# Transformer layer: attention, gated feed-forward and a gated memory block

A Trainium2 kernel in raw Bass, and a series of changes to it. Each change is traced through the code, then its result is given.

Most fp32 matmul operands are split into a high and a low part, and the Tensor engine (PE) sums the cross products in PSUM. The attention loop runs `STEPS * BATCH` steps: `score_qk` runs `LEAD` steps ahead so that the Vector engine can take row maxima, and `score_kq` then forms scores with the maximum folded in through extra rows of `ring`, which the Scalar engine (ACT) exponentiates. Between scores, `shared_bank` passes layer-norm transposes, the next batch's projections, output projections and maximum transposes through the single PSUM bank `MB`. SP and ACT move split rows into `ring` by DMA, and the Pool engine makes low parts, divisions and deviations. Engines and DMAs are ordered by counted semaphores such as `lnT_ready`, `x_f`, `qk_f` and `ring_in`.

## The inputs

The reference program's inputs, by name, type and shape:

~~~text
L0_attn_a_x: float32 [4, 512, 256]
L0_attn_a_Wq: float32 [256, 256]
L0_attn_a_bq: float32 [256]
L0_attn_a_Wk: float32 [256, 256]
L0_attn_a_bk: float32 [256]
L0_attn_a_Wv: float32 [256, 256]
L0_attn_a_bv: float32 [256]
L0_attn_a_Wo: float32 [256, 256]
L0_attn_a_bo: float32 [256]
L0_attn_b_Wv: float32 [256, 256]
L0_attn_b_Wg: float32 [256, 256]
L0_attn_b_bg: float32 [256]
L0_attn_b_Wq: float32 [256, 256]
L0_attn_b_bq: float32 [256]
L0_attn_b_Wo: float32 [256, 256]
L0_ffn_W1: float32 [1024, 256]
L0_ffn_W2: float32 [256, 1024]
L0_ffn_W3: float32 [1024, 256]
~~~

## The kernel

This version passes the check below. Parts that the changes do not touch are left out, as marked.

~~~python
from contextlib import ExitStack
import concourse.bass as bass
from concourse import mybir
F32 = mybir.dt.float32
F32R = mybir.dt.float32r
ALU = mybir.AluOpType
ACT = mybir.ActivationFunctionType
AX = mybir.AxisListType
P = 128
BATCH, SEQ, D = 4, 512, 256
HEADS, HD = 16, 16
HID = 1024
TT = SEQ // P
KD = D // P
GROUPS = 4
GH = HEADS // GROUPS
PAIRS = HEADS // 2
FT = HID // P
STEPS = PAIRS * TT
LEAD = 13
LAST_GROUP = BATCH * GROUPS
LN_AT = (30, 0)
QK_AT = ((2, 4), (6, 8), (10, 12), (14, 16))
OUT_AT = ((18,), (22, 24))
V_AT = ((20,), (26, 28))
MAX_AT = 5
NORM_AT = (24, 19, 19)
STAT_AT = (18, 12, 12)
PLACE_AT = 29
SPLIT_AT = STEPS - LEAD
HALF = 64
KROWS, MROW = 3 * HD, 3 * HD
ROW_OF = ((0, 0, 1), (0, 1, 0))
LAG = 2
DMA = 16
EPS = 1e-5
DECAY = 0.95
HAD_AT = (4, 5, 6, 8)
FILL = 448
MSCALE = float((1.0 - DECAY) ** 0.5)
QI, KI = 0, 1
QDMAS = 6 * DMA
def build(nc, x, wq, wk, wv, wo, bqk_d, bv, bo, mv_, mg, mq, bgq_d, mo, w1, w2, w3, ident_d, had_d, out):
    ctx = ExitStack()
    with ctx:
        def sb(name, shape, dt=F32):
            return ctx.enter_context(nc.sbuf_tensor(name, shape, dt))
        def sem(name):
            return ctx.enter_context(nc.semaphore(name))
        X = sb("X", [P, BATCH * TT, D])
        XNs = sb("XNs", [P, TT, D])
# ... lines 52 to 55 left out
        PR = sb("PR", [P, 8, SEQ])
# ... lines 57 to 61 left out
        OT = sb("OT", [P, SEQ // 32, 32])
# ... lines 63 to 82 left out
        bst = sb("bst", [P, BATCH * TT, 6])
        mom = sb("mom", [P, BATCH * TT, 2])
        veps = sb("veps", [P, BATCH * TT])
        rstd = sb("rstd", [P, BATCH * TT])
        eps = sb("eps", [P, BATCH * TT])
        mhalf = sb("mhalf", [P, BATCH * TT])
        decay = sb("decay", [P, 1])
        spare = sb("spare", [P, 1])
        PS = ctx.enter_context(nc.psum_tensor("PS", [P, 8, SEQ], F32))
        KQ0, QK0 = 0, 3
        QK_BANK, V_BANK, HAD_BANK = (2, 6, 7, 0), (1, 2), (0, 1, 2, 6)
        OB, MB = PS[:, 6, :], PS[:, 7, :]
        wscr = nc.dram_tensor("weight_scratch", [3, P, KD * HID], F32, kind="Internal").ap()
        W_UP, W_LIN, W_MEM = range(3)
        def parts(slot):
            v = ring[:, :, :, :, :].rearrange("p u q a n -> p (u q a n)")
            n = KD * HID
            return v[:, 2 * slot * n:(2 * slot + 1) * n], v[:, (2 * slot + 1) * n:(2 * slot + 2) * n]
        def quarter(slot, i):
            return tuple(v[:, i * SEQ:(i + 1) * SEQ] for v in parts(slot))
        x_in = [sem(f"x_in{b}") for b in range(BATCH)]
        first_in = [sem(f"first_in{t}") for t in range(TT)]
        first_xns, wq_in, wk_in = (sem(n) for n in ("first_xns", "wq_in", "wk_in"))
        wv_in, wo_in, bias_in, ident_in, const_in, w2_in, ones_in = (
            sem(n) for n in ("wv_in", "wo_in", "bias_in", "ident_in", "const_in", "w2_in", "ones_in"))
# ... lines 108 to 131 left out
        def rows(qk, n_part, blk):
            return [slice(HALF * blk + i, HALF * blk + KROWS, 3) for i, p in enumerate(ROW_OF[qk]) if p == n_part]
        def by_half(v, raw):
            if raw:
                return v.rearrange("p (c k b) -> p c b k", b=2, k=HALF)
            return v.rearrange("p k (c n) -> p (k c) n", n=P).rearrange("p c (b k) -> p c b k", b=2)
        def split_tile(b, n, part):
            t, more = ((qh, AOh), (ql, AOl))[part]
            return more[:, n % 2, :] if b == 0 and n > 1 else t[:, n % 2, :]
        def ring_rows(b, n, part):
            mt, qk = n // 2, n % 2
            return [(ring[r, b % 2, qk, 4 * mt:4 * mt + 4, :].bitcast(F32),
                     split_tile(b, n, part)[HALF * blk:HALF * blk + HALF, :].bitcast(F32))
                    for blk in range(2) for r in rows(qk, part, blk)]
        def hadamard_part(j):
            return X[:, 2 * TT + 2 * j:2 * TT + 2 * j + 2, :].rearrange("p t n -> p (t n)")
        block = ctx.enter_context(nc.Block())
        @block.sync
        def _(sp):
            xv = x.rearrange("b (t p) d -> b p t d", p=P)
            for t in range(2):
                sp.dma_start(X[:, t, :], xv[0, :, t, :]).then_inc(first_in[t], DMA)
            sp.dma_start(qf[:, 0, :].rearrange("p (k n) -> p k n", k=KD),
                         wq.rearrange("(k p) n -> p k n", p=P)).then_inc(wq_in, DMA)
            sp.dma_start(ident[:, :], ident_d).then_inc(ident_in, DMA)
            sp.wait_ge(wq_in, DMA)
            sp.dma_start(had[:, :], had_d).then_inc(w2_in, DMA)
            sp.dma_start(PR[:, 0:4, :].rearrange("p a (u n) -> p (a u) n", n=D),
                         w2.rearrange("(f p) n -> p f n", p=P)).then_inc(w2_in, DMA)
            sp.wait_ge(one_done, 1)
            for u in range(2):
                for blk in range(2):
                    r = HALF * blk + MROW
                    sp.dma_start(ring[r:r + 2, u, KI, :, :].bitcast(F32),
                                 AOf[0:2, :].unsqueeze(1).broadcast_to([2, PAIRS, SEQ])).then_inc(ones_in, DMA)
            sp.dma_start(X[:, TT:2 * TT, :], xv[1, :, :, :]).then_inc(x_in[1], DMA)
            sp.dma_start(bvt[:, :], bv.partition_broadcast(P)).then_inc(const_in, DMA)
            sp.dma_start(bot[:, :], bo.partition_broadcast(P)).then_inc(const_in, DMA)
            sp.dma_start(bgq[:, :], bgq_d).then_inc(const_in, DMA)
            def ring_load(b, n):
                for part in range(2):
                    sp.wait_ge((qk_hi, qk_lo)[part], 4 * b + n + 1)
                    for args in ring_rows(b, n, part):
                        sp.dma_start(*args).then_inc(ring_in[n], DMA)
            def max_rows(S):
                b, g = S // GROUPS, S % GROUPS
                sp.wait_ge(mt_ready, S + 1)
                for blk in range(2):
                    r = HALF * blk + MROW
                    sp.dma_start(ring[r:r + 2, b % 2, QI, 2 * g:2 * g + 2, :].bitcast(F32),
                                 mT[16 * blk:16 * blk + 16, :]).then_inc(mrow_in, DMA)
            def weights_in(w):
                sp.wait_ge(scr_w[w], (4 if w == W_MEM else 1) * DMA)
                sp.dma_start(parts(w)[1].bitcast(F32), wscr[w, :, :]).then_inc(w_in[w], DMA)
            def layout(w, j, k, src):
                sp.dma_start(wscr[w, :, j * SEQ:(j + k) * SEQ].rearrange("p (k n) -> p k n", k=KD),
                             src.rearrange("(k p) n -> p k n", p=P)).then_inc(scr_w[w], DMA)
            ring_load(0, 0)
            for n in range(2):
                sp.wait_ge(ring_in[n], QDMAS)
            ring_load(0, 2)
            ring_load(0, 3)
            max_rows(0)
            for b in range(BATCH):
                for s in range(STEPS):
                    if b == 0 and s == 0:
                        layout(W_UP, 0, 4, w1)
                        layout(W_LIN, 0, 4, w3)
                    if b == 0 and s == 9:
                        sp.wait_ge(w2l_done, FT // 2)
                        for c in range(2, BATCH):
                            sp.dma_start(X[:, c * TT:(c + 1) * TT, :], xv[c, :, :, :]).then_inc(x_in[c], DMA)
                    if b == BATCH - 1 and s == 0:
                        sp.wait_ge(st_ready, 2 * STEPS * b)
                        weights_in(W_UP)
                        weights_in(W_LIN)
                    if s % 8 == MAX_AT:
                        S = (STEPS * b + s + LEAD) // 8 - 1
                        if S < LAST_GROUP:
                            max_rows(S)
                    if b == 0 and s == 24:
                        for j, src in enumerate((mv_, mg, mq, mo)):
                            layout(W_MEM, j, 1, src)
                    if b < BATCH - 1:
                        for n in range(4):
                            if s == QK_AT[n][-1] + 2:
                                ring_load(b + 1, n)
            sp.wait_ge(st_ready, 2 * STEPS * BATCH)
            weights_in(W_MEM)
            ov = out.rearrange("b (t p) d -> b p t d", p=P)
            for c in range(BATCH):
                for half in range(2):
                    sp.wait_ge(x_done, 2 * (3 * BATCH + c) + half + 1)
                    sp.dma_start(ov[c, :, 2 * half:2 * half + 2, :], X[:, c * TT + 2 * half:c * TT + 2 * half + 2, :])\
                        .then_inc(out_done, DMA)
            sp.wait_ge(out_done, 2 * DMA * BATCH)
        @block.tensor
        def _(pe):
            def mm(dst, lhsT, rhs, start, stop):
                return nc.tensor.matmul(dst, lhsT, rhs, start=start, stop=stop, skip_group_check=True)
            def split_mm(dst, pairs, start=True, stop=True):
                n = 3 * len(pairs)
                ops = [(l, r) for ll, lh, rl, rh in pairs for l, r in ((ll, rh), (lh, rl), (lh, rh))]
                for i, (l, r) in enumerate(ops):
                    last = mm(dst, l, r, start and i == 0, stop and i == n - 1)
                return last
            def ln_transpose(dt, bank):
                for t in range(TT):
                    last = nc.tensor.transpose(bank[:, t * P:(t + 1) * P], XNs[:, t, dt * P:(dt + 1) * P], ident[:, :])
                last.then_inc(lnT_ready, 1)
            def xt(par, kt):
                return xTl[:, par, kt, :], xTh[:, par, kt, :]
            def project_qk(b, n, part, bank=MB):
                w, m = n % 2, n // 2 * P
                ops = [(1, 1, 0), (0, 1, 0), (0, 0, 0), (1, 1, 1), (0, 1, 1), (0, 0, 1)]
                if b == 0:
                    ops = [(1, 1, 0), (0, 1, 0), (1, 1, 1), (0, 1, 1), (0, 0, 0), (0, 0, 1)]
                for i in part:
                    lo, r, kt = ops[i]
                    if n == 0 and lo:
                        pe.wait_ge(x_hi, 2 * b + kt + 1)
                    if n == 0 and not r:
                        pe.wait_ge(x_lo, 2 * b + kt + 1)
                    lhsT = (WAl if lo else WAh)[:, w, kt, m:m + P]
                    last = mm(bank, lhsT, xt(0, kt)[r], i == 0, i == 5)
                if 5 in part:
                    last.then_inc(qk_ready, 1)
            def project_v(b, half, part, bank=MB):
                ops = [(t, kt, l, w) for t in range(2) for kt in range(KD) for l, w in ((0, WAh), (1, WAl), (1, WAh))]
                for i in range(6 * part, 6 * part + 6):
                    t, kt, l, w = ops[i]
                    tok = (2 * half + t) * P
                    last = mm(bank[:, t * D:(t + 1) * D], xt(0, kt)[l][:, tok:tok + P], w[:, 2, kt, :],
                              i % 6 == 0, i % 6 == 5)
                if part == 1:
                    last.then_inc(v_ready, 1)
            def out_projection(half, part, bank=MB):
                for t in range(2):
                    ts = slice((2 * half + t) * P, (2 * half + t + 1) * P)
                    last = split_mm(bank[:, t * D:(t + 1) * D],
                                    [(AOl[:, 2 + part, ts], AOh[:, 2 + part, ts], WOl[:, part, :], WOh[:, part, :])],
                                    part == 0 and t == 0, part == 1)
                if part == 1:
                    last.then_inc(wo_ready, 1)
            def score_qk(U, h):
                b, p, t = U // STEPS, U % STEPS // TT, U % TT
                i, blk = 2 * U + h, 1 - h
                r = HALF * blk
                mm(PS[:, QK0 + i % 3, :], ring[r:r + KROWS, b % 2, QI, p, t * P:(t + 1) * P],
                   ring[r:r + KROWS, b % 2, KI, p, :], True, True).then_inc(s1_ready, 1)
            def score_kq(K, h):
                b, S, i = K // STEPS, K // 8, K % 8
                kt, p = i // 2, 2 * (S % GROUPS) + i % 2
                j, r = 2 * K + h, HALF * h
                mm(PS[:, KQ0 + j % 3, :], ring[r:r + MROW + 2, b % 2, KI, p, kt * P:(kt + 1) * P],
                   ring[r:r + MROW + 2, b % 2, QI, p, :], True, True).then_inc(st_ready, 1)
            def wait_qk(U, h):
                if U % 16 == 0 and h == 0:
                    b, mt = U // STEPS, U % STEPS // 16
                    pe.wait_ge(ring_in[2 * mt], QDMAS * (b + 1))
                    pe.wait_ge(ring_in[2 * mt + 1], QDMAS * (b + 1))
                if 2 * U + h >= 3:
                    pe.wait_ge(max_done, 2 * U + h - 2)
            def wait_kq(K, h):
                if K % 8 == 0 and h == 0:
                    pe.wait_ge(mrow_in, 2 * DMA * (K // 8 + 1))
                if K == 0 and h == 0:
                    pe.wait_ge(ones_in, 4 * DMA)
                if 2 * K + h >= 3:
                    pe.wait_ge(exp_done, 2 * K + h - 2)
            def weigh_values(a):
                S, kt = a // 4, a % 4
                g = S % GROUPS
                pe.wait_ge(exp_done, 4 * a + 4)
                if kt == 0:
                    pe.wait_ge(vp_ready, S + 1)
                    if S:
                        pe.wait_ge(ot_done, S)
                for j in range(GH):
                    last = mm(OB[32 * j:32 * j + 32, :], Vp[:, kt, GH * g + j, :], PR[:, (4 * a + j) % 8, :],
                              kt == 0, kt == TT - 1)
                last.then_inc(av_done, 1)
            def keep_busy(count, bank, n):
                for _ in range(count):
                    mm(bank[:, 0:n], AOf[:, 0:P], AOf[:, 0:n], True, True)
# ... lines 317 to 319 left out
            for t in range(TT):
                pe.wait_ge(first_xns, t + 1)
                for dt in range(KD):
                    last = nc.tensor.transpose(PS[:, dt, t * P:(t + 1) * P], XNs[:, t, dt * P:(dt + 1) * P], ident[:, :])
# ... lines 324 to 326 left out
                    keep_busy(1, MB, P)
            keep_busy(1, MB, SEQ)
            for n in range(4):
                if n < 2:
                    pe.wait_ge(wlo_done, n + 1)
                project_qk(0, n, range(6), PS[:, QK_BANK[n], :])
            pe.wait_ge(wlo_done, 3)
            for half in range(2):
                if half:
                    pe.wait_ge(qk_lo, 1)
                for part in range(2):
                    project_v(0, half, part, PS[:, V_BANK[half], :])
            keep_busy(6, PS[:, 5, :], SEQ)
            pe.wait_ge(qk_hi, 4)
            pe.wait_ge(qk_lo, 4)
            for U in range(LEAD):
                for h in range(2):
                    wait_qk(U, h)
                    score_qk(U, h)
                if U == 4:
                    pe.wait_ge(fly_done, 3)
                    pe.wait_ge(v_copied, 2)
                if U in HAD_AT:
                    j = HAD_AT.index(U)
                    mm(PS[:, HAD_BANK[j], :], had[:, :], PR[:, 4 + j, :], True, True).then_inc(had_ready, 1)
                elif U < 8:
                    keep_busy(1, MB, FILL)
                elif U == LEAD - 2:
                    pe.wait_ge(xns_ready, 1)
                    pe.wait_ge(mt_ready, 1)
                    ln_transpose(0, MB)
                else:
                    pe.wait_ge(w2h_done, 3)
                    keep_busy(1, PS[:, 2, :], FILL)
                if U == 8:
                    pe.wait_ge(ml_done, 1)
                    nc.tensor.transpose(MB[0:32, 0:P], ms[:, :, :, :].rearrange("p a b k -> p (a b k)"), ident[:, :])\
                        .then_inc(mps_ready, 1)
            pe.wait_ge(w2h_done, FT // 2)
            def shared_bank(K, b, s):
                more, turned = b < BATCH - 1, K + LEAD
                if s == LN_AT[0] and more:
                    pe.wait_ge(xns_ready, b + 2)
                    pe.wait_ge(mt_ready, turned // 8)
                    ln_transpose(0, MB)
                if s == LN_AT[1]:
                    pe.wait_ge(x_f, 2 * b + 1)
                    ln_transpose(1, MB)
                if s % 8 == MAX_AT:
                    S = turned // 8 - 1
                    if S < LAST_GROUP:
                        pe.wait_ge(ml_done, S + 1)
                        pe.wait_ge(mt_ready, S)
                        if s // 8 == 0 and more:
                            pe.wait_ge(qk_f, 4 * b + 1)
                        elif s // 8 == 0:
                            pe.wait_ge(x_f, 2 * (b + 1))
                        elif s // 8 == 1 and more:
                            pe.wait_ge(qk_f, 4 * b + 3)
                        elif s // 8 == 2 and more:
                            pe.wait_ge(v_copied, 2 * (b + 1) + 1)
                        elif s // 8 == 2:
                            pe.wait_ge(x_done, 2 * b - 1)
                        elif more:
                            pe.wait_ge(v_copied, 2 * (b + 2))
                        nc.tensor.transpose(MB[0:32, 0:P], ms[:, :, :, :].rearrange("p a b k -> p (a b k)"),
                                            ident[:, :]).then_inc(mps_ready, 1)
                for n in range(4):
                    if s in QK_AT[n] and more:
                        if s == QK_AT[n][0]:
                            if n == 0:
                                pe.wait_ge(x_f, 2 * (b + 1))
                            elif n == 2:
                                pe.wait_ge(qk_f, 4 * b + 2)
                            else:
                                pe.wait_ge(mt_ready, turned // 8)
                        i = 3 * QK_AT[n].index(s)
                        project_qk(b + 1, n, range(i, i + 3))
                if s == OUT_AT[0][0] and b:
                    pe.wait_ge(aol_done, 2 * b)
                    if more:
                        pe.wait_ge(qk_f, 4 * b + 4)
                    else:
                        pe.wait_ge(mt_ready, turned // 8)
                    for part in range(2):
                        out_projection(0, part)
                if s in OUT_AT[1] and b:
                    if s == OUT_AT[1][0]:
                        pe.wait_ge(mt_ready, turned // 8)
                    out_projection(1, OUT_AT[1].index(s))
                if s == V_AT[0][0] and more:
                    if b:
                        pe.wait_ge(x_done, 2 * b - 1)
                    else:
                        pe.wait_ge(qk_f, 4)
                    for part in range(2):
                        project_v(b + 1, 0, part)
                if s in V_AT[1] and more:
                    if s == V_AT[1][0] and b:
                        pe.wait_ge(x_done, 2 * b)
                    elif s == V_AT[1][0]:
                        pe.wait_ge(mt_ready, turned // 8)
                    project_v(b + 1, 1, V_AT[1].index(s))
            for K in range(STEPS * BATCH):
                b, s = K // STEPS, K % STEPS
                for h in range(2):
                    wait_kq(K, h)
                    if K + LEAD < STEPS * BATCH:
                        wait_qk(K + LEAD, h)
                    score_kq(K, h)
                    if K + LEAD < STEPS * BATCH:
# ... lines 438 to 442 left out
            def attention_out():
                pe.wait_ge(aol_done, 2 * BATCH)
                for half in range(2):
                    for part in range(2):
                        out_projection(half, part, PS[:, 6 + half, :])
            def ffn_chunk(n, f0, par, last, left=None, left_at=0):
                w1h, w1l = (v.rearrange("p (k n) -> p k n", k=KD) for v in parts(W_UP))
                w3h, w3l = (v.rearrange("p (k n) -> p k n", k=KD) for v in parts(W_LIN))
                def down(f):
                    if f == 0:
                        pe.wait_ge(x_done, 2 * (n + BATCH) - 2 * (n == 0))
                    pe.wait_ge(hl_done, FT * f0 + f + 1)
                    for t in range(TT):
                        ts = slice(t * P, (t + 1) * P)
                        last_ = split_mm(PS[:, 4 + t // 2, t % 2 * D:(t % 2 + 1) * D],
                                         [(AOl[:, f % 4, ts], AOh[:, f % 4, ts], W2l[:, f, :], W2h[:, f, :])],
                                         f == 0 and t % 2 == 0, f == FT - 1)
                        if f == FT - 1 and t % 2:
                            last_.then_inc(y_ready, 1)
                pe.wait_ge(x_hi, 2 * (n + BATCH + 1))
                for f in range(FT):
# ... lines 464 to 485 left out
                    if f == 4 and not last:
                        pe.wait_ge(xns_ready, n + BATCH + 1)
                        if n == 0:
                            pe.wait_ge(x_done, 2 * BATCH)
                        ln_transpose(0, PS[:, 6, :])
                        ln_transpose(1, PS[:, 7, :])
# ... lines 492 to 496 left out
                def products(par, m, w, x_lo_part, x_hi_part, ready=None):
                    ms_ = slice(m * P, (m + 1) * P)
                    ops = [(wt[:, w, k, ms_], xTh[:, par, k, :]) for k in range(KD) for wt in (wl, wh)] * x_hi_part
                    ops += [(wh[:, w, k, ms_], xTl[:, par, k, :]) for k in range(KD)] * x_lo_part
                    for i, (l, r) in enumerate(ops):
                        last = mm(PS[:, 3 * m + w, :], l, r, i == 0 and x_hi_part, i == len(ops) - 1 and x_lo_part)
                    if ready:
                        last.then_inc(ready, 1)
                def load_out(c, m):
                    pe.wait_ge(ll_done, KD * c + m + 1)
                    for t in range(TT):
                        ts = slice(t * P, (t + 1) * P)
                        last = split_mm(PS[:, 6 + t // 2, t % 2 * D:(t % 2 + 1) * D],
                                        [(AOl[:, m, ts], AOh[:, m, ts], wl[:, 3, m, :], wh[:, 3, m, :])],
                                        m == 0 and t % 2 == 0, m == KD - 1)
                        if m == KD - 1 and t % 2:
                            last.then_inc(y_ready, 1)
# ... lines 514 to 537 left out
            pe.wait_ge(w2l_done, FT // 2)
            pe.wait_ge(max_done, 2 * STEPS * BATCH)
            for c in range(BATCH):
                ffn_chunk(c, c, c % 2, False, attention_out if c == 0 else None, 1)
# ... lines 542 to 546 left out
        def _(act):
            def hi(dst, src, scale=1.0):
                return nc.scalar.activation(dst, src, ACT.Copy, scale=scale)
            def ln_evacuate(L, dt, bank):
                act.wait_ge(lnT_ready, 2 * L + dt + 1)
                act.wait_ge(x_lo, 2 * L - 1 + dt)
                hi(xf[:, dt, :], bank).then_inc(x_f, 1)
            def ln_hi(L, dt, par):
                act.wait_ge(x_f, 2 * (L - 1) + dt + 1)
                hi(xTh[:, par, dt, :], xf[:, dt, :]).then_inc(x_hi, 1)
            def qk_evacuate(b, n):
                act.wait_ge(qk_ready, 4 * b + n + 1)
                act.wait_ge(qk_lo, 4 * b + n - 1)
                nc.scalar.activation(qf[:, n % 2, :], MB, ACT.Identity, bias=bqk[:, n:n + 1]).then_inc(qk_f, 1)
            def qk_split(b, n):
                act.wait_ge(qk_f, 4 * (b - 1) + n + 1)
                act.wait_ge(ring_in[(n + 2) % 4], QDMAS * (b + (n > 1)))
                hi(qh[:, n % 2, :], qf[:, n % 2, :]).then_inc(qk_hi, 1)
            def v_evacuate(b, half, bank=MB):
                act.wait_ge(v_ready, 2 * b + half + 1)
                if b:
                    act.wait_ge(vp_ready, 4 * b)
                hi(vst[:, 2 * half:2 * half + 2, :].rearrange("p t n -> p (t n)"), bank).then_inc(v_copied, 1)
            def max_evacuate(S):
                act.wait_ge(mps_ready, S + 1)
                if S:
                    act.wait_ge(mrow_in, 2 * DMA * S)
                hi(mT[:, :], MB[0:32, 0:P]).then_inc(mt_ready, 1)
            for t in range(2, TT):
                act.dma_start(X[:, t, :], x.rearrange("b (t p) d -> b p t d", p=P)[0, :, t, :])\
# ... lines 577 to 584 left out
            for i in range(2):
                act.wait_ge((wq_in, wk_in)[i], DMA)
                hi(by_half(WAh[:, i, :, :], False), by_half(qf[:, i, :], True)).then_inc(whi_done, 1)
            act.wait_ge(wv_in, DMA)
# ... lines 589 to 593 left out
            for n in range(4):
# ... lines 595 to 597 left out
                if n == 1:
                    for part, ready in ((0, qk_hi), (1, qk_lo)):
                        act.wait_ge(ready, 2)
                        for args in ring_rows(0, 1, part):
                            act.dma_start(*args).then_inc(ring_in[1], DMA)
            for half in range(2):
                v_evacuate(0, half, PS[:, V_BANK[half], :])
            for n in range(2):
                act.wait_ge(ring_in[n], QDMAS)
            for e in range(2):
                for j in range(GH):
# ... lines 609 to 618 left out
                    .then_inc(w2h_done, 1)
            act.wait_ge(wo_in, 8 * DMA)
            hi(WOh[:, :, :].rearrange("p g n -> p (g n)"), OT[:, :, :].rearrange("p a c -> p (a c)")).then_inc(whi_done, 1)
            ln_evacuate(1, 0, MB)
            ln_hi(1, 0, 0)
            for K in range(STEPS * BATCH):
                b, s = K // STEPS, K % STEPS
                for blk in range(2):
                    j = 2 * K + blk
                    act.wait_ge(st_ready, j + 1)
                    if blk == 0 and K % 2 == 0 and K >= 4:
                        act.wait_ge(av_done, K // 2 - 1)
                    nc.scalar.activation(PR[:, j % 8, :], PS[:, KQ0 + j % 3, :], ACT.Exp, scale=HD ** -0.5)\
                        .then_inc(exp_done, 1)
                if s == LN_AT[0] and b < BATCH - 1:
                    ln_evacuate(b + 2, 0, MB)
                if s == LN_AT[1]:
                    ln_evacuate(b + 1, 1, MB)
                if s % 8 == MAX_AT and (K + LEAD) // 8 - 1 < LAST_GROUP:
                    max_evacuate((K + LEAD) // 8 - 1)
                if b < BATCH - 1:
                    for n in range(4):
                        if s == QK_AT[n][-1]:
                            qk_evacuate(b + 1, n)
                    for half in range(2):
# ... lines 644 to 663 left out
            def ffn_chunk(n, f0, par, last):
                for f in range(FT):
                    act.wait_ge(g_ready, FT * f0 + f + 1)
                    nc.scalar.activation(PR[:, f % 2, :], PS[:, f % 2, :], ACT.Silu).then_inc(sg_done, 1)
                    act.wait_ge(hf_done, FT * f0 + f + 1)
                    if n == 0 and f == 2:
                        act.wait_ge(wo_ready, 2 * BATCH)
                    hi(AOh[:, f % 4, :], PR[:, 2 + f % 2, :]).then_inc(hh_done, 1)
                    if f == 5 and not last:
                        for dt in range(KD):
                            ln_evacuate(n + BATCH + 1, dt, PS[:, 6 + dt, :])
                            ln_hi(n + BATCH + 1, dt, 1 - par)
            def mem_chunk(n, par):
                c0 = n - BATCH
                def sigmoid(dst, bank, bias, ready, m, done):
                    act.wait_ge(ready, KD * c0 + m + 1)
                    nc.scalar.activation(dst, bank, ACT.Sigmoid, bias=bias).then_inc(done, 1)
                def gate(m):
                    sigmoid(PR[:, m, :], PS[:, 3 * m + 1, :], bgq[:, m:m + 1], bg_ready, m, bsg_done)
                def query(m):
                    sigmoid(PR[:, 2 + m, :], PS[:, 3 * m + 2, :], bgq[:, 2 + m:3 + m], bq_ready, m, bsq_done)
                def load_hi(m):
                    act.wait_ge(load_done, KD * c0 + m + 1)
                    hi(AOh[:, m, :], PR[:, 4 + m, :]).then_inc(lh_done, 1)
                gate(0)
                query(0)
# ... lines 690 to 696 left out
                load_hi(1)
            act.wait_ge(const_in, 3 * DMA)
            for c in range(BATCH):
                ffn_chunk(c, c, c % 2, False)
# ... lines 701 to 705 left out
        def _(dve):
            def pause():
                nc.vector.memset(spare[:, :], 0.0)
            def tile_statistics(x_tile, column):
                return nc.vector.bn_stats(bst[:, column, :], X[:, x_tile, :])
            def moments(n0, count, n):
                dve.wait_ge(bst_done, n)
                pause()
                for t in range(count):
                    last = nc.vector.bn_aggr(mom[:, n0 + t, :], bst[:, n0 + t, :])
                last.then_inc(mom_done, 1)
            def statistics(X0, n0, count, n):
                for t in range(count):
                    last = tile_statistics(X0 + t, n0 + t)
                last.then_inc(bst_done, 1)
                moments(n0, count, n)
            def normalise_tile(x_tile, column, t):
                return nc.vector.tensor_scalar(XNs[:, t, :], X[:, x_tile, :], mom[:, column:column + 1, 0],
                                               rstd[:, column:column + 1], ALU.subtract, ALU.mult)
            def normalise(X0, n0, L):
                if L:
                    dve.wait_ge(lnT_ready, 2 * L)
                for t in range(TT):
                    last = normalise_tile(X0 + t, n0 + t, t)
                last.then_inc(xns_ready, 1)
            def lo(dst, src, h):
                return nc.vector.tensor_tensor(dst, src, h.bitcast(F32), ALU.subtract)
            def row_max(U, h):
                S, p, t = U // 8, U // TT % 2, U % TT
                i, blk = 2 * U + h, 1 - h
                dve.wait_ge(s1_ready, i + 1)
                if U % 8 == 0 and h == 0 and S >= 2:
                    dve.wait_ge(ml_done, S - 1)
                nc.vector.tensor_reduce(mxr[:, S % 2, blk, TT * p + t:TT * p + t + 1], PS[:, QK0 + i % 3, :], AX.X,
                                        ALU.max, negate=True).then_inc(max_done, 1)
            nc.vector.memset(AOf[:, :], 1.0).then_inc(one_done, 1)
            nc.vector.memset(OTn[:, :, :], 0.0).then_inc(zero_done, 1)
            nc.vector.memset(decay[:, :], DECAY)
            for t in range(TT):
                dve.wait_ge(first_in[t], DMA)
                last = tile_statistics(t, t)
            last.then_inc(bst_done, 1)
            moments(0, TT, 1)
            for i in range(2):
                dve.wait_ge(whi_done, i + 1)
                lo(by_half(WAl[:, i, :, :], False), by_half(qf[:, i, :], True), by_half(WAh[:, i, :, :], False))\
                    .then_inc(wlo_done, 1)
                if i == 0:
                    dve.wait_ge(rstd_done, 1)
                    for t in range(TT):
                        normalise_tile(t, t, t).then_inc(first_xns, 1)
            for dt in range(KD):
                dve.wait_ge(x_hi, dt + 1)
                lo(xTl[:, 0, dt, :], PS[:, dt, :], xTh[:, 0, dt, :]).then_inc(x_lo, 1)
            dve.wait_ge(whi_done, 3)
            lo(WAl[:, 2, :, :].rearrange("p k n -> p (k n)"), xf[:, 0, :],
               WAh[:, 2, :, :].rearrange("p k n -> p (k n)")).then_inc(wlo_done, 1)
            dve.wait_ge(bias_in, 2 * DMA)
            for n in range(4):
                if n == 2:
                    dve.wait_ge(x_in[1], DMA)
                    statistics(TT, TT, TT, 2)
                dve.wait_ge(qk_hi, n + 1)
# ... lines 769 to 774 left out
            def transpose_out(S):
                dve.wait_ge(av_done, 4 * S + 4)
                if S:
                    dve.wait_ge(otn_done, S)
                else:
                    dve.wait_ge(wol_done, 1)
                nc.vector.transpose(OT[:, :, :].rearrange("p a c -> p (a c)"), OB).then_inc(ot_done, 1)
            def reciprocal_sum(S):
                dve.wait_ge(ot_done, S + 1)
                nc.vector.reciprocal(rec[:, :], OT[:, :, HD]).then_inc(rec_done, 1)
            def transpose_back(S):
                dve.wait_ge(otn_done, S + 1)
                if S > 1:
                    dve.wait_ge(aol_done, S // 2)
                nc.vector.transpose(AOf[:, :], OTn[:, :, :].rearrange("p a c -> p (a c)")).then_inc(aof_ready, 1)
            def add_attention(b, half, bank=MB):
                dve.wait_ge(wo_ready, 2 * b + half + 1)
                dve.wait_ge(bo_added, b + 1)
                v = X[:, TT * b + 2 * half:TT * b + 2 * half + 2, :].rearrange("p t n -> p (t n)")
                nc.vector.tensor_tensor(v, v, bank, ALU.add).then_inc(x_done, 1)
            def w_split_hi(w, i):
                if i == 0:
                    dve.wait_ge(w_in[w], DMA)
                h, raw = quarter(w, i)
                nc.vector.tensor_copy(h, raw.bitcast(F32)).then_inc(lhi_done, 1)
            for K in range(STEPS * BATCH):
# ... lines 801 to 808 left out
                S = K // 8 - 1
# ... lines 810 to 818 left out
                if b < BATCH - 1 and STAT_AT[b] <= s < STAT_AT[b] + 4:
                    t, c = s - STAT_AT[b], (b + 2) % BATCH
                    if t == 0 and c:
                        dve.wait_ge(x_in[c], DMA)
                    elif t == 0:
                        dve.wait_ge(x_done, 2)
                    done = tile_statistics(TT * c + t, TT * c + t)
                    if t == 3:
# ... lines 827 to 831 left out
            S = LAST_GROUP - 1
# ... lines 833 to 835 left out
            def prepare(n, X0):
                statistics(X0, 0, TT, n + 6)
            def ffn_chunk(n, f0, c4, X0, last, split_mem=False, prepared=False):
                for f in range(FT):
# ... lines 840 to 843 left out
                    dve.wait_ge(hh_done, FT * f0 + f + 1)
                    lo(AOl[:, f % 4, :], PR[:, 2 + f % 2, :], AOh[:, f % 4, :]).then_inc(hl_done, 1)
                    if f == 1 and n == 0:
                        for half in range(2):
                            add_attention(BATCH - 1, half, PS[:, 6 + half, :])
                    if f == 1 and not last and not prepared:
                        dve.wait_ge(x_done, 2 * (n + BATCH) - 2 * (n == 0))
                        pause()
                        prepare(n, X0)
                    if f == 3 and not last:
                        dve.wait_ge(rstd_done, n + 6)
                        normalise(X0, 0, n + BATCH + 1)
                    if split_mem and f == 5:
# ... lines 857 to 863 left out
            def add_output(n, c4, bank):
                for half in range(2):
                    dve.wait_ge(y_ready, 2 * n + half + 1)
                    v = X[:, c4 + 2 * half:c4 + 2 * half + 2, :].rearrange("p t n -> p (t n)")
                    nc.vector.tensor_tensor(v, v, PS[:, bank + half, :], ALU.add).then_inc(x_done, 1)
# ... lines 869 to 903 left out
            def reciprocal_deviation(n0, count, n):
                pool.wait_ge(mom_done, n)
                nc.gpsimd.tensor_tensor(veps[:, n0:n0 + count], mom[:, n0:n0 + count, 1], eps[:, n0:n0 + count], ALU.add)\
                    .then_inc(veps_done, 1)
                pool.wait_ge(veps_done, n)
                nc.gpsimd.tensor_tensor(rstd[:, n0:n0 + count], veps[:, n0:n0 + count], mhalf[:, n0:n0 + count], ALU.pow)\
                    .then_inc(rstd_done, 1)
            def lo(dst, src, h):
                return nc.gpsimd.tensor_tensor(dst, src, h.bitcast(F32), ALU.subtract)
            def normalise_tile(x_tile, column, t):
                return nc.gpsimd.tensor_scalar(XNs[:, t, :], X[:, x_tile, :], mom[:, column:column + 1, 0],
                                               rstd[:, column:column + 1], ALU.subtract, ALU.mult)
            def x_lo_part(L, dt, par):
                pool.wait_ge(x_hi, 2 * L + dt + 1)
                lo(xTl[:, par, dt, :], xf[:, dt, :], xTh[:, par, dt, :]).then_inc(x_lo, 1)
            def qk_lo_part(b, n):
                pool.wait_ge(qk_hi, 4 * b + n + 1)
                lo(ql[:, n % 2, :], qf[:, n % 2, :], qh[:, n % 2, :]).then_inc(qk_lo, 1)
            def split_max(S):
                pool.wait_ge(max_done, 16 * (S + 1))
                if S:
                    pool.wait_ge(mps_ready, S)
                m = mxr[:, S % 2, :, :]
                nc.gpsimd.tensor_copy(ms[:, :, 0, :].bitcast(F32R), m).then_inc(mh_done, 1)
                pool.wait_ge(mh_done, S + 1)
                nc.gpsimd.tensor_tensor(ms[:, :, 1, :].bitcast(F32R), m, ms[:, :, 0, :], ALU.subtract).then_inc(ml_done, 1)
            def place_values(b, g):
                pool.wait_ge(v_copied, 2 * b + 2)
                if b:
                    pool.wait_ge(av_done, 16 * b + 4 * g - 12)
                cs = slice(g * GH * HD, (g + 1) * GH * HD)
                nc.gpsimd.tensor_tensor(Vp[:, :, GH * g:GH * (g + 1), 0:HD],
                                        vst[:, :, cs].rearrange("p t (h c) -> p t h c", c=HD),
                                        bvt[:, cs].rearrange("p (h c) -> p h c", c=HD).unsqueeze(1)
                                        .broadcast_to([P, TT, GH, HD]), ALU.add).then_inc(vp_ready, 1)
            def divide(S):
                pool.wait_ge(rec_done, S + 1)
                if S > 1 and S % 2 == 0:
                    pool.wait_ge(aof_ready, S // 2)
                c = HD * (S % 2)
                nc.gpsimd.tensor_tensor(OTn[:, :, c:c + HD], OT[:, :, 0:HD],
                                        rec[:, :].unsqueeze(2).broadcast_to([P, SEQ // 32, HD]), ALU.mult)\
                    .then_inc(otn_done, 1)
            def output_lo(n):
                pool.wait_ge(aoh_done, n)
                lo(AOl[:, 2 + (n - 1) % 2, :], AOf[:, :], AOh[:, 2 + (n - 1) % 2, :]).then_inc(aol_done, 1)
            def add_bo(b):
                pool.wait_ge(*((xns_ready, b) if b else (first_xns, TT)))
                v = X[:, TT * b:TT * (b + 1), :]
                nc.gpsimd.tensor_tensor(v, v, bot[:, :].unsqueeze(1).broadcast_to([P, TT, D]), ALU.add).then_inc(bo_added, 1)
# ... lines 954 to 1031 left out
            def prepare(n, par):
                reciprocal_deviation(0, TT, n + 6)
                for dt in range(KD):
                    x_lo_part(n + BATCH + 1, dt, 1 - par)
            for n in range(3 * BATCH - 1):
                prepare(n, n % 2)
def kernel(**inputs):
# ... lines 1039 to 1059 left out
    args = {k: nc.dram_tensor(f"in_{k}", v.shape, mb.dt.from_np(v.dtype), kind="ExternalInput").ap()
            for k, v in arrays.items()}
    args["out"] = nc.dram_tensor("out_0", [BATCH, SEQ, D], F32, kind="ExternalOutput").ap()
# ... lines 1063 to 1066 left out
~~~

## The check

Each version is built for the chip and then run in the instruction-level simulator with its race detector on. The run must end, and the outputs must be finite and agree with the reference within bounds. A version can fail by a data race (a PSUM bank conflict among them), a semaphore race, a deadlock, NaN or inf, wrong values, a read of memory that it has not written, or a refusal by the build. The simulator fills memory that was never written with NaN and refuses most reads of bytes that still belong to an earlier tile.

## Change 1, to the kernel above

~~~diff
--- before.py
+++ after.py
@@ -36,7 +36,7 @@
 EPS = 1e-5
 DECAY = 0.95
 HAD_AT = (4, 5, 6, 8)
-FILL = 448
+FILL = 384
 MSCALE = float((1.0 - DECAY) ** 0.5)
 QI, KI = 0, 1
 QDMAS = 6 * DMA
@@ -154,20 +154,19 @@
             sp.dma_start(qf[:, 0, :].rearrange("p (k n) -> p k n", k=KD),
                          wq.rearrange("(k p) n -> p k n", p=P)).then_inc(wq_in, DMA)
             sp.dma_start(ident[:, :], ident_d).then_inc(ident_in, DMA)
-            sp.wait_ge(wq_in, DMA)
-            sp.dma_start(had[:, :], had_d).then_inc(w2_in, DMA)
             sp.dma_start(PR[:, 0:4, :].rearrange("p a (u n) -> p (a u) n", n=D),
                          w2.rearrange("(f p) n -> p f n", p=P)).then_inc(w2_in, DMA)
+            sp.dma_start(had[:, :], had_d).then_inc(w2_in, DMA)
+            sp.dma_start(X[:, TT:2 * TT, :], xv[1, :, :, :]).then_inc(x_in[1], DMA)
+            sp.dma_start(bvt[:, :], bv.partition_broadcast(P)).then_inc(const_in, DMA)
+            sp.dma_start(bot[:, :], bo.partition_broadcast(P)).then_inc(const_in, DMA)
+            sp.dma_start(bgq[:, :], bgq_d).then_inc(const_in, DMA)
             sp.wait_ge(one_done, 1)
             for u in range(2):
                 for blk in range(2):
                     r = HALF * blk + MROW
                     sp.dma_start(ring[r:r + 2, u, KI, :, :].bitcast(F32),
                                  AOf[0:2, :].unsqueeze(1).broadcast_to([2, PAIRS, SEQ])).then_inc(ones_in, DMA)
-            sp.dma_start(X[:, TT:2 * TT, :], xv[1, :, :, :]).then_inc(x_in[1], DMA)
-            sp.dma_start(bvt[:, :], bv.partition_broadcast(P)).then_inc(const_in, DMA)
-            sp.dma_start(bot[:, :], bo.partition_broadcast(P)).then_inc(const_in, DMA)
-            sp.dma_start(bgq[:, :], bgq_d).then_inc(const_in, DMA)
             def ring_load(b, n):
                 for part in range(2):
                     sp.wait_ge((qk_hi, qk_lo)[part], 4 * b + n + 1)
@@ -336,7 +335,9 @@
                     pe.wait_ge(qk_lo, 1)
                 for part in range(2):
                     project_v(0, half, part, PS[:, V_BANK[half], :])
-            keep_busy(6, PS[:, 5, :], SEQ)
+            for n, landed, count in ((0, 4, 2), (0, 6, 2), (1, 4, 1)):
+                pe.wait_ge(ring_in[n], landed * DMA)
+                keep_busy(count, PS[:, 5, :], SEQ)
             pe.wait_ge(qk_hi, 4)
             pe.wait_ge(qk_lo, 4)
             for U in range(LEAD):
@@ -746,14 +747,13 @@
                 last = tile_statistics(t, t)
             last.then_inc(bst_done, 1)
             moments(0, TT, 1)
+            dve.wait_ge(rstd_done, 1)
+            for t in range(TT):
+                normalise_tile(t, t, t).then_inc(first_xns, 1)
             for i in range(2):
                 dve.wait_ge(whi_done, i + 1)
                 lo(by_half(WAl[:, i, :, :], False), by_half(qf[:, i, :], True), by_half(WAh[:, i, :, :], False))\
                     .then_inc(wlo_done, 1)
-                if i == 0:
-                    dve.wait_ge(rstd_done, 1)
-                    for t in range(TT):
-                        normalise_tile(t, t, t).then_inc(first_xns, 1)
             for dt in range(KD):
                 dve.wait_ge(x_hi, dt + 1)
                 lo(xTl[:, 0, dt, :], PS[:, dt, :], xTh[:, 0, dt, :]).then_inc(x_lo, 1)
~~~

The change cuts FILL, issues the SP loads of w2, had, X and the constants earlier, normalises before the weight low parts on the Vector engine, and spreads five keep_busy matmuls over three ring_in waits. Two things are to be checked: whether each ring_in count waited for stands for one definite set of landed DMAs, and whether normalise_tile's wait on rstd_done is met ahead of the wlo_done work.

`ring_load(0, 0)` waits for `qk_hi` 1 and issues the part 0 rows, then waits for `qk_lo` 1 and issues the part 1 rows. `ROW_OF[0]` is `(0, 0, 1)` and there are two blocks, so that is four DMAs and then two, each adding 16 to `ring_in[0]`. SP waits on `ring_in` only after all six are out.

The DMA page of the Trainium skill states that completion is not FIFO per issuing engine. The entry `(0, 4, 2)` waits for 64: the four part 0 loads meet it, and so do two of them with both part 1 loads. The count names no definite set, which is a semaphore race. `(1, 4, 1)` repeats the fault on ACT's four and two DMAs, later in PE's order; `(0, 6, 2)` needs all six. A chip's data would not suffer: `keep_busy` reads `AOf`, and `wait_qk` asks for `QDMAS` before scores read `ring`.

`moments(0, TT, 1)` raises `mom_done` just before the moved wait, and `reciprocal_deviation` waits only on `mom_done` and `veps_done`, so nothing in that function needs `wlo_done`; Pool's lines ahead of its first call are left out.

Verdict: it fails with a semaphore race.

Result: the version failed with a semaphore race.

~~~text
SemaphoreRace: PE (I-355) waits for semaphore $146 ring_in0 >= 64, which can be met by SP (I-68) (incremented it to 16), SP (I-69) (incremented it to 32), SP (I-70) (incremented it to 48), SP (I-71) (incremented it to 64) and also by SP (I-70) (incremented it to 48), SP (I-71) (incremented it to 64), SP (I-73) (incremented it to 80), SP (I-74) (incremented it to 96): on hardware the wait may pass after either.
~~~

## Change 2, to the kernel above

~~~diff
--- before.py
+++ after.py
@@ -36,7 +36,7 @@
 EPS = 1e-5
 DECAY = 0.95
 HAD_AT = (4, 5, 6, 8)
-FILL = 448
+FILL = 384
 MSCALE = float((1.0 - DECAY) ** 0.5)
 QI, KI = 0, 1
 QDMAS = 6 * DMA
@@ -154,20 +154,19 @@
             sp.dma_start(qf[:, 0, :].rearrange("p (k n) -> p k n", k=KD),
                          wq.rearrange("(k p) n -> p k n", p=P)).then_inc(wq_in, DMA)
             sp.dma_start(ident[:, :], ident_d).then_inc(ident_in, DMA)
-            sp.wait_ge(wq_in, DMA)
-            sp.dma_start(had[:, :], had_d).then_inc(w2_in, DMA)
             sp.dma_start(PR[:, 0:4, :].rearrange("p a (u n) -> p (a u) n", n=D),
                          w2.rearrange("(f p) n -> p f n", p=P)).then_inc(w2_in, DMA)
+            sp.dma_start(had[:, :], had_d).then_inc(w2_in, DMA)
+            sp.dma_start(X[:, TT:2 * TT, :], xv[1, :, :, :]).then_inc(x_in[1], DMA)
+            sp.dma_start(bvt[:, :], bv.partition_broadcast(P)).then_inc(const_in, DMA)
+            sp.dma_start(bot[:, :], bo.partition_broadcast(P)).then_inc(const_in, DMA)
+            sp.dma_start(bgq[:, :], bgq_d).then_inc(const_in, DMA)
             sp.wait_ge(one_done, 1)
             for u in range(2):
                 for blk in range(2):
                     r = HALF * blk + MROW
                     sp.dma_start(ring[r:r + 2, u, KI, :, :].bitcast(F32),
                                  AOf[0:2, :].unsqueeze(1).broadcast_to([2, PAIRS, SEQ])).then_inc(ones_in, DMA)
-            sp.dma_start(X[:, TT:2 * TT, :], xv[1, :, :, :]).then_inc(x_in[1], DMA)
-            sp.dma_start(bvt[:, :], bv.partition_broadcast(P)).then_inc(const_in, DMA)
-            sp.dma_start(bot[:, :], bo.partition_broadcast(P)).then_inc(const_in, DMA)
-            sp.dma_start(bgq[:, :], bgq_d).then_inc(const_in, DMA)
             def ring_load(b, n):
                 for part in range(2):
                     sp.wait_ge((qk_hi, qk_lo)[part], 4 * b + n + 1)
@@ -336,7 +335,9 @@
                     pe.wait_ge(qk_lo, 1)
                 for part in range(2):
                     project_v(0, half, part, PS[:, V_BANK[half], :])
-            keep_busy(6, PS[:, 5, :], SEQ)
+            keep_busy(2, PS[:, 5, :], SEQ)
+            pe.wait_ge(ring_in[0], QDMAS)
+            keep_busy(3, PS[:, 5, :], SEQ)
             pe.wait_ge(qk_hi, 4)
             pe.wait_ge(qk_lo, 4)
             for U in range(LEAD):
@@ -746,14 +747,13 @@
                 last = tile_statistics(t, t)
             last.then_inc(bst_done, 1)
             moments(0, TT, 1)
+            dve.wait_ge(rstd_done, 1)
+            for t in range(TT):
+                normalise_tile(t, t, t).then_inc(first_xns, 1)
             for i in range(2):
                 dve.wait_ge(whi_done, i + 1)
                 lo(by_half(WAl[:, i, :, :], False), by_half(qf[:, i, :], True), by_half(WAh[:, i, :, :], False))\
                     .then_inc(wlo_done, 1)
-                if i == 0:
-                    dve.wait_ge(rstd_done, 1)
-                    for t in range(TT):
-                        normalise_tile(t, t, t).then_inc(first_xns, 1)
             for dt in range(KD):
                 dve.wait_ge(x_hi, dt + 1)
                 lo(xTl[:, 0, dt, :], PS[:, dt, :], xTh[:, 0, dt, :]).then_inc(x_lo, 1)
~~~

The change cuts FILL, reorders the early SP loads without the wq_in wait, moves the first normalise_tile loop ahead of the WAl subtractions, and splits keep_busy around a ring_in[0] wait. Two things are to be checked: whether ring_in[0] reaches QDMAS without needing later Tensor engine work, and whether every reader of the reordered loads still waits for a w2_in, x_in[1] or const_in count that covers its data.

`ring_load(0, 0)` adds six times 16 to `ring_in[0]`, which is `QDMAS`, 96, after `qk_hi` 1 and `qk_lo` 1. All four `project_qk(0, n, ...)` calls stand ahead of the new wait. Behind it, the starting kernel already reached `wait_qk(0, 0)` with the same `ring_in[0]` count before its first score. Only three `keep_busy` matmuls move behind the wait, and they carry no increment. The next increments come from `ring_load(1, 0)`, after SP's own `ring_in` waits, so 96 means exactly these six DMAs.

The reordered loads keep their totals: 32 on `w2_in`, 16 on `x_in[1]`, 48 on `const_in`. The `had` and `w2` transfers were already issued back to back, so swapping them changes nothing that a count proves. `statistics(TT, TT, TT, 2)` still follows `dve.wait_ge(x_in[1], DMA)`, and ACT waits for `3 * DMA`; the Pool engine's waits ahead of `bvt` and `bot` are in lines left out, but the change touches none of them, and the three `const_in` loads keep their order and count. The dropped `wq_in` wait was on SP's own load into `qf`, and `one_done` comes from the Vector engine's first memset, of `AOf`; neither guarded these destinations. `normalise_tile` still follows `rstd_done` 1, and `reciprocal_deviation`, which raises it, waits for nothing that the moved loop now precedes.

Verdict: it passes the check.

Result: the version passed the check.

## Change 3, on top of change 2

~~~diff
--- before.py
+++ after.py
@@ -19,6 +19,8 @@
 STEPS = PAIRS * TT
 LEAD = 13
 LAST_GROUP = BATCH * GROUPS
+TAIL = 2 * (STEPS * BATCH - LEAD)
+TAIL_BANKS = (2, 4, 5, 3, 0, 1)
 LN_AT = (30, 0)
 QK_AT = ((2, 4), (6, 8), (10, 12), (14, 16))
 OUT_AT = ((18,), (22, 24))
@@ -92,6 +94,8 @@
         KQ0, QK0 = 0, 3
         QK_BANK, V_BANK, HAD_BANK = (2, 6, 7, 0), (1, 2), (0, 1, 2, 6)
         OB, MB = PS[:, 6, :], PS[:, 7, :]
+        def kq_bank(j):
+            return KQ0 + j % 3 if j < TAIL else TAIL_BANKS[(j - TAIL) % 6]
         wscr = nc.dram_tensor("weight_scratch", [3, P, KD * HID], F32, kind="Internal").ap()
         W_UP, W_LIN, W_MEM = range(3)
         def parts(slot):
@@ -282,7 +286,7 @@
                 b, S, i = K // STEPS, K // 8, K % 8
                 kt, p = i // 2, 2 * (S % GROUPS) + i % 2
                 j, r = 2 * K + h, HALF * h
-                mm(PS[:, KQ0 + j % 3, :], ring[r:r + MROW + 2, b % 2, KI, p, kt * P:(kt + 1) * P],
+                mm(PS[:, kq_bank(j), :], ring[r:r + MROW + 2, b % 2, KI, p, kt * P:(kt + 1) * P],
                    ring[r:r + MROW + 2, b % 2, QI, p, :], True, True).then_inc(st_ready, 1)
             def wait_qk(U, h):
                 if U % 16 == 0 and h == 0:
@@ -296,8 +300,13 @@
                     pe.wait_ge(mrow_in, 2 * DMA * (K // 8 + 1))
                 if K == 0 and h == 0:
                     pe.wait_ge(ones_in, 4 * DMA)
-                if 2 * K + h >= 3:
-                    pe.wait_ge(exp_done, 2 * K + h - 2)
+                j = 2 * K + h
+                if TAIL < j < TAIL + 4:
+                    pe.wait_ge(max_done, 2 * STEPS * BATCH - 3 + j - TAIL)
+                elif j > TAIL:
+                    pe.wait_ge(exp_done, j - 5)
+                elif j >= 3:
+                    pe.wait_ge(exp_done, j - 2)
             def weigh_values(a):
                 S, kt = a // 4, a % 4
                 g = S % GROUPS
@@ -352,10 +361,6 @@
                     mm(PS[:, HAD_BANK[j], :], had[:, :], PR[:, 4 + j, :], True, True).then_inc(had_ready, 1)
                 elif U < 8:
                     keep_busy(1, MB, FILL)
-                elif U == LEAD - 2:
-                    pe.wait_ge(xns_ready, 1)
-                    pe.wait_ge(mt_ready, 1)
-                    ln_transpose(0, MB)
                 else:
                     pe.wait_ge(w2h_done, 3)
                     keep_busy(1, PS[:, 2, :], FILL)
@@ -366,28 +371,29 @@
             pe.wait_ge(w2h_done, FT // 2)
             def shared_bank(K, b, s):
                 more, turned = b < BATCH - 1, K + LEAD
-                if s == LN_AT[0] and more:
-                    pe.wait_ge(xns_ready, b + 2)
-                    pe.wait_ge(mt_ready, turned // 8)
-                    ln_transpose(0, MB)
-                if s == LN_AT[1]:
-                    pe.wait_ge(x_f, 2 * b + 1)
-                    ln_transpose(1, MB)
+                for dt in range(KD):
+                    if s == LN_AT[dt]:
+                        pe.wait_ge(xns_ready, b + 1)
+                        if dt == 0:
+                            pe.wait_ge(mt_ready, min(GROUPS * b + 1, LAST_GROUP))
+                        else:
+                            pe.wait_ge(x_f, 2 * b + 1)
+                        ln_transpose(dt, MB)
                 if s % 8 == MAX_AT:
                     S = turned // 8 - 1
                     if S < LAST_GROUP:
                         pe.wait_ge(ml_done, S + 1)
                         pe.wait_ge(mt_ready, S)
-                        if s // 8 == 0 and more:
-                            pe.wait_ge(qk_f, 4 * b + 1)
-                        elif s // 8 == 0:
+                        if s // 8 == 0:
                             pe.wait_ge(x_f, 2 * (b + 1))
                         elif s // 8 == 1 and more:
-                            pe.wait_ge(qk_f, 4 * b + 3)
+                            pe.wait_ge(qk_f, 4 * b + 2)
+                        elif s // 8 == 1:
+                            pe.wait_ge(x_done, 2 * b - 1)
                         elif s // 8 == 2 and more:
-                            pe.wait_ge(v_copied, 2 * (b + 1) + 1)
+                            pe.wait_ge(qk_f, 4 * b + 4)
                         elif s // 8 == 2:
-                            pe.wait_ge(x_done, 2 * b - 1)
+                            pe.wait_ge(x_done, 2 * b)
                         elif more:
                             pe.wait_ge(v_copied, 2 * (b + 2))
                         nc.tensor.transpose(MB[0:32, 0:P], ms[:, :, :, :].rearrange("p a b k -> p (a b k)"),
@@ -629,7 +635,7 @@
                     act.wait_ge(st_ready, j + 1)
                     if blk == 0 and K % 2 == 0 and K >= 4:
                         act.wait_ge(av_done, K // 2 - 1)
-                    nc.scalar.activation(PR[:, j % 8, :], PS[:, KQ0 + j % 3, :], ACT.Exp, scale=HD ** -0.5)\
+                    nc.scalar.activation(PR[:, j % 8, :], PS[:, kq_bank(j), :], ACT.Exp, scale=HD ** -0.5)\
                         .then_inc(exp_done, 1)
                 if s == LN_AT[0] and b < BATCH - 1:
                     ln_evacuate(b + 2, 0, MB)
~~~

The change rotates the last score_kq outputs over six PSUM banks, and moves the dt 0 ln_transpose into shared_bank with new waits before the maximum transposes. Two things are to be checked: whether the max_done and exp_done waits in wait_kq free each TAIL_BANKS bank before it is rewritten, and whether the order of ln_transpose calls matches the ln_evacuate calls that wait on lnT_ready.

`TAIL` is 230, so the last `score_qk` outputs, 253 to 255, sit in banks 4, 5 and 3. Outputs 231, 232 and 233 take those banks after `max_done` 254, 255 and 256. Output 230 takes bank 2 after `exp_done` 228, past its last reader 227. Outputs 234 and 235 take banks 0 and 1 after 229 and 230, past 228 and 229. From 236 the earlier user is `j - 6`, covered by `exp_done` at `j - 5`. The banks are free.

ACT calls `ln_evacuate(1, 0, MB)` before its step loop, and it waits for `lnT_ready` 3; counts 1 and 2 belong to normalisation 0 by `2 * L + dt + 1`. The deleted `ln_transpose(0, MB)` supplied count 3. The next transpose is now dt 1 at `s == 0`, behind `pe.wait_ge(x_f, 2 * b + 1)`, which is `x_f` 1. That `x_f` comes from the parked `ln_evacuate`. PE waits for ACT and ACT for PE: deadlock at K 0.

A second circle lies at K 109: `x_done` 5 is awaited at step 13, but its `out_projection` comes at step 18.

Verdict: it deadlocks.

Result: the version deadlocked.

~~~text
DeadlockException: Deadlock detected!
simulate(): machine quiescent with 23 timeline(s) still parked — deadlock:
  core 0 I-4298: parked on SemWait { wait: SyncWait { sync_type: semaphore, id: 134, ant_name: Some("lnT_ready"), wait_mode: sem_ge_imm, wait_value: Some(3), wait_reg: None }, receive_overhead_ns: 4 }
  core 0 I-445: parked on DeviceAcquire { device: Engine { engine: PE, component: WAIT_STAGE }, role: OTHER, parts: DeviceParts { mask: 65535, mode: 0 } }
  core 0 I-445: parked on SemWait { wait: SyncWait { sync_type: semaphore, id: 135, ant_name: Some("x_f"), wait_mode: sem_ge_imm, wait_value: Some(1), wait_reg: None }, receive_overhead_ns: 29 }
  core 0 I-446: parked on DeviceAcquire { device: Engine { engine: PE, component: WAIT_STAGE }, role: OTHER, parts: DeviceParts { mask: 65535, mode: 0 } }
[cut]
~~~

## Change 4, to the kernel above

~~~diff
--- before.py
+++ after.py
@@ -351,10 +351,6 @@
                     mm(PS[:, HAD_BANK[j], :], had[:, :], PR[:, 4 + j, :], True, True).then_inc(had_ready, 1)
                 elif U < 8:
                     keep_busy(1, MB, FILL)
-                elif U == LEAD - 2:
-                    pe.wait_ge(xns_ready, 1)
-                    pe.wait_ge(mt_ready, 1)
-                    ln_transpose(0, MB)
                 else:
                     pe.wait_ge(w2h_done, 3)
                     keep_busy(1, PS[:, 2, :], FILL)
@@ -365,28 +361,29 @@
             pe.wait_ge(w2h_done, FT // 2)
             def shared_bank(K, b, s):
                 more, turned = b < BATCH - 1, K + LEAD
-                if s == LN_AT[0] and more:
-                    pe.wait_ge(xns_ready, b + 2)
-                    pe.wait_ge(mt_ready, turned // 8)
-                    ln_transpose(0, MB)
-                if s == LN_AT[1]:
-                    pe.wait_ge(x_f, 2 * b + 1)
-                    ln_transpose(1, MB)
+                for dt in range(KD):
+                    if s == LN_AT[dt]:
+                        pe.wait_ge(xns_ready, b + 1)
+                        if dt == 0:
+                            pe.wait_ge(mt_ready, min(GROUPS * b + 1, LAST_GROUP))
+                        else:
+                            pe.wait_ge(x_f, 2 * b + 1)
+                        ln_transpose(dt, MB)
                 if s % 8 == MAX_AT:
                     S = turned // 8 - 1
                     if S < LAST_GROUP:
                         pe.wait_ge(ml_done, S + 1)
                         pe.wait_ge(mt_ready, S)
-                        if s // 8 == 0 and more:
-                            pe.wait_ge(qk_f, 4 * b + 1)
-                        elif s // 8 == 0:
+                        if s // 8 == 0:
                             pe.wait_ge(x_f, 2 * (b + 1))
                         elif s // 8 == 1 and more:
-                            pe.wait_ge(qk_f, 4 * b + 3)
+                            pe.wait_ge(qk_f, 4 * b + 2)
+                        elif s // 8 == 1:
+                            pe.wait_ge(x_done, 2 * b - 1)
                         elif s // 8 == 2 and more:
-                            pe.wait_ge(v_copied, 2 * (b + 1) + 1)
+                            pe.wait_ge(qk_f, 4 * b + 4)
                         elif s // 8 == 2:
-                            pe.wait_ge(x_done, 2 * b - 1)
+                            pe.wait_ge(x_done, 2 * b)
                         elif more:
                             pe.wait_ge(v_copied, 2 * (b + 2))
                         nc.tensor.transpose(MB[0:32, 0:P], ms[:, :, :, :].rearrange("p a b k -> p (a b k)"),
~~~

The change drops the ln_transpose at U == LEAD - 2, issues both halves from shared_bank at the LN_AT steps, and renumbers the waits before the maximum transposes. Two things are to be checked: whether lnT_ready reaches the count that ln_evacuate(1, 0, MB) needs before Tensor engine work that depends on it, and whether MB has been evacuated before each transpose of ms overwrites it.

Before its step loop ACT runs `ln_evacuate(1, 0, MB)`, which waits for `lnT_ready` at `2 * L + dt + 1`, that is 3, and then raises `x_f` to 1. Counts 1 and 2 belong to normalisation 0; the `ln_transpose(0, MB)` deleted at `U == LEAD - 2` gave the third. With `LN_AT` equal to `(30, 0)`, `shared_bank` meets dt 1 first, at K 0, and there waits `pe.wait_ge(x_f, 2 * b + 1)`, which is 1, before `ln_transpose(dt, MB)`.

So `lnT_ready` stays at 2 until `x_f` is 1, and `x_f` stays at 0 until `lnT_ready` is 3. ACT's queue is strict FIFO by the Trainium skill's PSUM page, so no exponential behind the evacuation runs either, and the kernel deadlocks.

`MB` has a fault of its own. At step 5 the first branch now asks for `x_f` 2, which `project_qk(1, 0, ...)` already needed at step 2, and no longer for `qk_f` 1. The transpose of `ms` could overwrite the projection while `qk_evacuate` reads it. PE stops at K 0, so that point is never reached.

Verdict: it deadlocks.

Result: the version deadlocked.

~~~text
DeadlockException: Deadlock detected!
simulate(): machine quiescent with 23 timeline(s) still parked — deadlock:
  core 0 I-100: parked on SemWait { wait: SyncWait { sync_type: semaphore, id: 155, ant_name: Some("mt_ready"), wait_mode: sem_ge_imm, wait_value: Some(2), wait_reg: None }, receive_overhead_ns: 0 }
  core 0 I-4299: parked on SemWait { wait: SyncWait { sync_type: semaphore, id: 134, ant_name: Some("lnT_ready"), wait_mode: sem_ge_imm, wait_value: Some(3), wait_reg: None }, receive_overhead_ns: 4 }
  core 0 I-446: parked on DeviceAcquire { device: Engine { engine: PE, component: WAIT_STAGE }, role: OTHER, parts: DeviceParts { mask: 65535, mode: 0 } }
[cut]
~~~
